# A change to a kernel

A Trainium2 kernel in raw Bass. Each change is traced through the code before it is run; then its result is given, and at the end why.

## The inputs

From the reference program:

~~~python
kernel_name = 'mk_adaln_d2_jaxref_r8_f3e6c4'
~~~

The reference program's inputs, by name, type and shape:

~~~text
L0_attn_x: float32 [1, 2048, 256]
L0_attn_Wq: float32 [256, 256]
L0_attn_Wk: float32 [256, 16]
L0_attn_Wv: float32 [256, 16]
L0_attn_Wo: float32 [256, 256]
L0_attn_bo: float32 [256]
L0_ffn_gate_weight: float32 [8, 256]
L0_ffn_wi: float32 [8, 256, 1024]
L0_ffn_wo: float32 [8, 1024, 256]
L0_c: float32 [1, 256]
L0_wmod: float32 [256, 1536]
L1_attn_W_in: float32 [256, 768]
L1_attn_b_in: float32 [768]
L1_attn_W_out: float32 [256, 256]
L1_attn_b_out: float32 [256]
L1_attn_gamma: float32 [256]
L1_attn_beta: float32 [256]
L1_ffn_gate_w: float32 [8, 256]
L1_ffn_w1: float32 [8, 512, 256]
L1_ffn_w2: float32 [8, 256, 512]
L1_ffn_w3: float32 [8, 512, 256]
L1_c: float32 [1, 256]
L1_wmod: float32 [256, 1536]
~~~

## The kernel

This version passes the check below. Parts that the changes do not touch are left out, as marked.

~~~python
import concourse.bass as bass
from concourse import mybir
from contextlib import ExitStack
FP = mybir.dt.float32
BF = mybir.dt.bfloat16
U32 = mybir.dt.uint32
ALU = mybir.AluOpType
ACT = mybir.ActivationFunctionType
AX = mybir.AxisListType
P = 128
T = 2048
D = 256
NT = T // P
KH = D // P
H, HD = 16, 16
GH = 4
NG = H // GH
QC = 512
NC = T // QC
TQ = QC // P
MODS = 6
SA, CA, GA, SB, CB, GB = range(MODS)
EPS = 1e-5
NEG = -1e30
E = 8
F0, CAP = 1024, 320
F1 = 512
BLK = 128
NB = (2 * T + E * (BLK - 1)) // BLK
# ... lines 30 to 33 left out
ROT = 64
class Named:
    pass
def bcast(ap, n):
    return ap.unsqueeze(1).to_broadcast([ap.shape[0], n, ap.shape[1]])
def last_bcast(ap, n):
    return ap.unsqueeze(2).to_broadcast([ap.shape[0], ap.shape[1], n])
def stepper(eng, sem, count):
    def step(ins):
        count[0] += 1
        ins.then_inc(sem, 1)
        eng.wait_ge(sem, count[0])
    return step
# ... lines 47 to 51 left out
        last = nc.vector.bn_stats(k.stats[:, i, :], k.x[:, i, :])
    step(last)
    for i in tiles:
        last = nc.vector.bn_aggr(k.mv[:, i, :], k.stats[:, i, :])
# ... lines 56 to 60 left out
    last = nc.vector.bn_stats(k.stats[:, i, :], k.x[:, i, :])
# ... lines 62 to 72 left out
def ln_apply(nc, dve, step, k, q, scale, shift, rstd_ready, h_ready):
# ... lines 74 to 76 left out
        last = nc.vector.tensor_scalar(k.h[:, i, :], k.x[:, i, :], k.mv[:, i, 0:1], k.rstd[:, i:i + 1],
                                       ALU.subtract, ALU.mult)
# ... lines 79 to 81 left out
    nc.vector.tensor_tensor(hq, hq, bcast(shift, TQ), ALU.add).then_inc(h_ready, 1)
def ln_bias(nc, dve, k, q, rstd_ready, bias_ready):
# ... lines 84 to 86 left out
    nc.vector.scalar_tensor_tensor(k.nbias[:, s], k.mv[:, s, 0], -1.0, k.rstd[:, s],
                                   ALU.mult, ALU.mult).then_inc(bias_ready, 1)
def ln_normal(nc, act, k, q, bias_ready, norm_ready):
    act.wait_ge(bias_ready, q + 1)
    for i in range(TQ * q, TQ * (q + 1)):
        last = nc.scalar.activation(k.h[:, i, :], k.x[:, i, :], ACT.Identity, bias=k.nbias[:, i:i + 1],
                                    scale=k.rstd[:, i:i + 1])
    last.then_inc(norm_ready, 1)
def ln_modulate(nc, dve, step, k, q, scale, shift, norm_ready, h_ready):
    dve.wait_ge(norm_ready, q + 1)
    hq = quarter(k.h, q)
    step(nc.vector.tensor_tensor(hq, hq, bcast(scale, TQ), ALU.mult))
    nc.vector.tensor_tensor(hq, hq, bcast(shift, TQ), ALU.add).then_inc(h_ready, 1)
def transpose_quarter(nc, k, src, q, banks):
    out = []
    for half in range(KH):
# ... lines 103 to 181 left out
def phase_front(nc, k, a, sem, sb):
# ... lines 183 to 190 left out
    ctx = ExitStack()
    with ctx:
# ... lines 193 to 201 left out
        wmod = sb("wmod", [P, KH, MODS * D])
        modcol = sb("modcol", [P, 2, KH])
        rest = sb("rest", [P, 3, QC])
        gate_mag, gate_sgn = sb("gate_mag", [P, D]), sb("gate_sgn", [P, D])
        xh = k.h[:, 0:2 * TQ, :].rearrange("p (s i) d -> p s i d", s=2)
        hT = k.h[:, 2 * TQ:4 * TQ, :].rearrange("p i d -> p (i d)").rearrange("p (s t n) -> p s t n", s=2, t=KH)
# ... lines 208 to 220 left out
        inv = sb("inv_sum", [P, 2, H])
# ... lines 222 to 232 left out
        tp_done, hT_ready, pj_done, part_done = sem("f_tp_done"), sem("f_hT_ready"), sem("f_pj_done"), sem("f_part_done")
# ... lines 234 to 248 left out
        def _(pe):
# ... lines 250 to 252 left out
            def turn(c):
                pe.wait_ge(xh_ready, c + 1)
                if c:
                    pe.wait_ge(hT_ready, 2 * c)
# ... lines 257 to 261 left out
            def project(c, j):
                pe.wait_ge(hT_ready, 2 * c + 2)
# ... lines 264 to 276 left out
            def vals(r, c):
                free(r)
                pe.wait_ge(hT_ready, 2 * c + 2)
# ... lines 280 to 284 left out
            def mod_rows(r, n):
                free(r)
                pe.wait_ge(wmod_in[1], 16)
                for t in range(KH):
                    last = nc.tensor.matmul(bank(r)[:, 0:D], silu_c[:, t, :], wmod[:, t, D * n:D * (n + 1)],
                                            start=(t == 0), stop=(t == KH - 1))
                last.then_inc(ring_done, 1)
# ... lines 292 to 297 left out
            def maxima_product(dst, s, hs, qt, ck, w):
                c, g = groups[s]
                for j in range(4):
                    q0 = P * (qt % TQ) + 32 * j
                    last = nc.tensor.matmul(dst[32 * j:32 * (j + 1), :], qs[0:KROWS, c, GH * g + hs, q0:q0 + 32],
                                            ks[0:KROWS, QC * ck:QC * ck + w], start=True, stop=True,
                                            tile_position=(0, 32 * j))
# ... lines 305 to 355 left out
            def values(u):
# ... lines 357 to 365 left out
                for j in range(GH):
                    last = nc.tensor.matmul(ot[32 * j:32 * (j + 1), off:QC], vaug[:, kt, :],
                                            prob[:, u % 2, j, off:QC], start=(kt == 0), stop=(kt == TQ * (c + 1) - 1),
                                            tile_position=(0, 32 * j))
# ... lines 370 to 426 left out
        def _(act):
# ... lines 428 to 430 left out
            for layer, dst in enumerate((silu_c[:, :, :], k.mod[:, 1, GB, :].rearrange("p (t n) -> p t n", t=KH))):
                nc.scalar.activation(dst, last_bcast(c_col[:, layer, :], P), ACT.Silu).then_inc(silu_done, 1)
            def copy_turned(c):
                if c >= 2:
                    act.wait_ge(ring_done, at[("V", c - 2)] + 1)
                for half in range(KH):
                    act.wait_ge(tp_done, 2 * c + half + 1)
                    nc.scalar.activation(hT[:, c % 2, half, :], sc[0][:, half, :], ACT.Identity,
                                         bias=modcol[:, 0, half:half + 1], scale=modcol[:, 1, half:half + 1]).then_inc(hT_ready, 1)
            def piece(c, step, j):
# ... lines 441 to 444 left out
                else:
                    if c >= 2:
                        act.wait_ge(spilled[step], 16 * (c - 1))
                    nc.scalar.copy(parts[:, c % 2, step, j, :], pj[j]).then_inc(part_done, 1)
            def copy_mod(r, n):
                act.wait_ge(ring_done, r + 1)
                nc.scalar.copy(k.mod[:, 0, n, :], bank(r)[:, 0:D]).then_inc(ring_used[r % RING], 1)
# ... lines 452 to 461 left out
            def copy_out(s):
# ... lines 463 to 465 left out
                nc.scalar.copy(oT[c][:, g, :], ot[:, :]).then_inc(o_copied, 1)
# ... lines 467 to 473 left out
            for c in range(NC):
# ... lines 475 to 478 left out
                if c < BY_DVE:
                    for j in range(2):
                        act.wait_ge(rest_done, 4 * c + j + 1)
                        nc.scalar.copy(parts[:, c % 2, 1, j, :], rest[:, j, :]).then_inc(part_done, 1)
# ... lines 483 to 492 left out
            for u, (s, kt) in enumerate(units):
# ... lines 494 to 497 left out
                for pair in range(2):
                    h = place[("E", u, pair)]
                    act.wait_ge(s_done, h + 1)
                    nc.scalar.activation(prob[:, u % 2, 2 * pair:2 * pair + 2, off:QC], sc[h % 2][:, :, off:QC],
# ... lines 502 to 510 left out
        def _(dve):
            step = stepper(dve, k.dve_step, k.dve_steps)
# ... lines 513 to 515 left out
            def normal(c):
# ... lines 517 to 519 left out
                for i in range(TQ):
                    n = TQ * c + i
                    last = nc.vector.tensor_scalar(xh[:, c % 2, i, :], k.x[:, n, :], k.mv[:, n, 0:1], k.rstd[:, n:n + 1],
                                                   ALU.subtract, ALU.mult)
# ... lines 524 to 531 left out
            def gate_row(m):
                have(m)
                gate = k.mod[:, 0, m, :]
                step(nc.vector.tensor_scalar(gate_sgn[:, :], gate, 0.0, 2.0, ALU.is_ge, ALU.mult))
                step(nc.vector.scalar_tensor_tensor(gate_mag[:, :], gate, -1.0, gate, ALU.mult, ALU.max))
                step(nc.vector.tensor_scalar_max(gate_mag[:, :], gate_mag[:, :], 0.25))
                step(nc.vector.scalar_tensor_tensor(gate, gate_sgn[:, :], -1.0, gate_mag[:, :], ALU.add, ALU.mult))
            def scale_row(m):
                have(m)
                step(nc.vector.tensor_scalar_add(k.mod[:, 0, m, :], k.mod[:, 0, m, :], 1.0))
            def maxima(r, n):
# ... lines 543 to 545 left out
                w = (t + 1) * P if ck == c else QC
                dve.wait_ge(ring_done, r + 1)
                if ck == c:
                    nc.vector.tensor_tensor_reduce(unread[:, r % RING, 0:w], bank(r)[:, 0:w], causal[:, QC - w:QC], 1.0, NEG,
# ... lines 550 to 552 left out
                if n + 1 == upto[s]:
# ... lines 554 to 558 left out
                    step(nc.vector.tensor_tensor(m2[:, 1, :, :], mneg[:, :, :], m2[:, 0, :, :], ALU.subtract))
                    nc.vector.transpose(m2t[:, s, :], m2[:, :, :, :].rearrange("p s h t -> p (s h t)")).then_inc(rows_ready, 1)
            def normalise(r, i):
                dve.wait_ge(ring_done, r + 1)
                heads = bank(r)[:, :].rearrange("p (h d) -> p h d", d=32)
                step(nc.vector.reciprocal(inv[:, i % 2, :], heads[:, :, HD]))
                nc.vector.tensor_tensor(on[:, i % 2, :].rearrange("p (h d) -> p h d", d=HD), heads[:, :, 0:HD],
                                        last_bcast(inv[:, i % 2, :], HD), ALU.mult).then_inc(ring_used[r % RING], 1)
# ... lines 567 to 582 left out
            def split(c):
                for j in range(2):
                    dve.wait_ge(part_done, pieces_before(c) + j + 1)
                    nc.vector.tensor_tensor(rest[:, j, :], pj[j], parts[:, c % 2, 0, j, :], ALU.subtract).then_inc(rest_done, 1)
                kc = ks[:, QC * c:QC * (c + 1)]
                dve.wait_ge(part_done, pieces_before(c) + 3)
                nc.vector.scalar_tensor_tensor(rest[:, 2, :], kc, kpart[:, 1:2], pj[2], ALU.mult, ALU.add).then_inc(rest_done, 1)
                for j in range(2):
                    dve.wait_ge(part_done, pieces_before(c) + 3 + j + 1)
                    nc.vector.tensor_tensor(parts[:, c % 2, 2, j, :], rest[:, j, :], parts[:, c % 2, 1, j, :],
                                            ALU.subtract).then_inc(low_done, 1)
# ... lines 594 to 613 left out
            for u in range(NU):
# ... lines 615 to 617 left out
                if u == NU - 6:
                    scale_row(CB)
                    gate_row(GB)
# ... lines 621 to 626 left out
        def _(sp):
# ... lines 628 to 632 left out
            sp.dma_start(wmod[:, :, 0:2 * D], wm[:, :, 0:2 * D]).then_inc(wmod_in[0], 16)
# ... lines 634 to 639 left out
            sp.dma_start(wmod[:, :, 2 * D:MODS * D], wm[:, :, 2 * D:MODS * D]).then_inc(wmod_in[1], 16)
# ... lines 641 to 649 left out
            def load_queries(c, h0, h1, landed):
                for part in range(3):
                    sp.wait_ge(spilled[part], 16 * (c + 1))
                src = k.q_dram[c, :, :, :].rearrange("s (d h) n -> (s d) (h n)", d=HD)[:, QC * h0:QC * h1]
                dst = qs[:, c, :, :].rearrange("r h n -> r (h n)")[:, QC * h0:QC * h1]
# ... lines 655 to 673 left out
        def _(pool):
            step = stepper(pool, pool_step, [0])
            nc.gpsimd.memset(k.mhalf[:, :], -0.5).then_inc(half_set, 1)
            step(nc.gpsimd.memset(k.ident[:, :], 0.0))
            nc.gpsimd.affine_select(out=k.ident[:, :], in_=k.ident[:, :], compare_op=ALU.not_equal, fill=1.0,
# ... lines 679 to 683 left out
            nc.gpsimd.tensor_scalar(minus[:, 0, :], k.ident[:, :], -1.0, None, ALU.mult).then_inc(minus_set, 1)
            for n in range(1, 3):
                nc.gpsimd.tensor_scalar(minus[:, n, :], k.ident[:, :], kpart[:, n:n + 1], None, ALU.mult).then_inc(minus_set, 1)
# ... lines 687 to 693 left out
            nc.gpsimd.affine_select(out=causal[:, QC - P:QC], in_=causal[:, QC - P:QC], compare_op=ALU.is_ge, fill=NEG,
# ... lines 695 to 699 left out
            def fold_gate():
# ... lines 701 to 703 left out
                for t in range(KH):
                    nc.gpsimd.tensor_tensor(wo[:, t, :], wo[:, t, :], k.mod[:, 0, GA, :], ALU.mult).then_inc(wo_ready, 1)
                nc.gpsimd.tensor_tensor(bo[:, :], bo[:, :], k.mod[:, 0, GA, :], ALU.mult).then_inc(done, 1)
                pool.wait_ge(done, 1)
            def add_bias(c):
                nc.gpsimd.tensor_tensor(quarter(k.x, c), quarter(k.x, c), bcast(bo[:, :], TQ), ALU.add).then_inc(bias_added, 1)
# ... lines 710 to 712 left out
            def rstd2(n):
                c = done_order[n]
                pool.wait_ge(var2_ready, n + 1)
                s_ = slice(TQ * c, TQ * (c + 1))
                nc.gpsimd.tensor_tensor(k.rstd[:, s_], k.var[:, s_], k.mhalf[:, s_], ALU.pow).then_inc(rstd2_ready, 1)
            for u, (s, kt) in enumerate(units):
# ... lines 719 to 724 left out
                if u in diags:
                    off = (kt - TQ * groups[s][0]) * P
                    for pair in range(2):
                        pool.wait_ge(e_done, place[("E", u, pair)] + 1)
                        block_ = prob[:, u % 2, 2 * pair:2 * pair + 2, off:off + P]
                        nc.gpsimd.affine_select(out=block_, in_=block_, compare_op=ALU.is_ge, fill=0.0, base=0,
# ... lines 731 to 749 left out
SLOT_TILES = [(0, P), (P, P), (2 * P, CAP - 2 * P)]
NS0 = E * len(SLOT_TILES)
# ... lines 752 to 757 left out
            in_offset=bass.IndirectOffsetOnAxis(ap=k.tok0[0:rn, b:b + 1], axis=0)).then_inc(k.rows0_in[s], 16)
def phase_router0(nc, k, a, sem):
    NST = len(SLOT_TILES)
    ctx = ExitStack()
    with ctx:
        def sb(name, shape, dt=FP):
            return ctx.enter_context(nc.sbuf_tensor("r0_" + name, shape, dt))
        def psum(name, shape):
# ... lines 766 to 775 stand in the diff
        upper = sb("upper", [P, 1])
        cont, pri, one_hot = sb("cont", [P, E, NT]), sb("pri", [P, NT, E]), sb("one_hot", [P, NT, E])
        chosen = sb("chosen", [P, NT, E], BF)
        ex, weight = sb("ex", [P, NT, E]), sb("weight", [P, NT])
        tot, run, rank = sb("tot", [P, E, NT]), sb("run", [P, E, NT]), sb("rank", [P, NT, E])
        sel, hi2, pos, blk = sb("sel", [P, NT]), sb("hi2", [P, NT]), sb("pos", [P, NT]), sb("blk", [P, NT])
        full, sel_i = sb("full", [P, NT]), sb("sel_i", [P, NT], mybir.dt.int32)
        at_pos, at_blk = sb("at_pos", [P, NT, P], BF), sb("at_blk", [P, NT, NS0], BF)
        code = sb("code", [P, NT, 5, NS0], BF)
        w_part, w_left = sb("w_part", [P, 3, NT], BF), sb("w_left", [P, 2, NT])
# ... lines 786 to 796 stand in the diff
        rows_done, mod_ready = sem("r0_rows_done"), sem("r0_mod_ready")
        block = ctx.enter_context(nc.Block())
        @block.sync
        def _(sp):
            with nc.allow_non_contiguous_dma(reason="2048 numbers, off the critical path"):
                for t in range(KH):
                    sp.dma_start(gT[:, t, :], a.L0_ffn_gate_weight[:, P * t:P * (t + 1)].rearrange("e p -> p e")).then_inc(gate_in, 16)
            load_weights0(sp, k, a, 0, 0)
            sp.dma_start(wmod[:, :, :], a.L1_wmod.rearrange("(t p) n -> p t n", p=P)).then_inc(wmod_in, 16)
            hv = k.h_rows.rearrange("(i p) d -> p i d", p=P)
            for q in range(NC):
                sp.wait_ge(h_ready, q + 1)
                sp.dma_start(hv[:, TQ * q:TQ * (q + 1), :], quarter(k.h, q)).then_inc(kept_h, 16)
            xv = k.sum0[0:T, :].rearrange("(i p) d -> p i d", p=P)
            for q in range(NC):
                sp.dma_start(xv[:, TQ * q:TQ * (q + 1), :], quarter(k.x, q)).then_inc(kept_x, 16)
            load_weights0(sp, k, a, 1, 1)
            load_mix(sp, k, a)
            sp.wait_ge(kept_x, 16 * NC)
# ... lines 816 to 835 stand in the diff
                if q >= 2:
                    pe.wait_ge(hT_ready, 2 * (q - 1))
# ... lines 838 to 897 stand in the diff
                act.wait_ge(rows_done, n + 1)
                nc.scalar.copy(k.mod[:, 1, 2 * n:2 * n + 2, :].rearrange("p m d -> p (m d)"),
                               tp[n // 2][n % 2][:, :]).then_inc(mod_ready, 1)
        @block.vector
        def _(dve):
            step = stepper(dve, k.dve_step, k.dve_steps)
            tt, ts, stt = nc.vector.tensor_tensor, nc.vector.tensor_scalar, nc.vector.scalar_tensor_tensor
            step(nc.vector.memset(cont[:, :, :], 1.0))
            step(nc.vector.memset(cont[:, :, 0], 0.0))
            for q in range(NC):
                ln_bias(nc, dve, k, q, None, bias_ready)
            for q in range(NC):
                ln_modulate(nc, dve, step, k, q, k.mod[:, 0, CB, :], k.mod[:, 0, SB, :], norm_ready, h_ready)
            dve.wait_ge(iota_ready, 8)
            step(ts(upper[:, :], tok1[:, :], 64.5, None, ALU.is_gt))
            dve.wait_ge(log_done, NC)
            step(nc.vector.tensor_copy(logits[:, :, :], plog[:, :, :]))
            step(nc.vector.reduce_max(best[:, :], logits[:, :, :], AX.X))
            step(tt(pri[:, :, :], logits[:, :, :], last_bcast(best[:, :], E), ALU.is_equal))
            tt(diff[:, :, :], logits[:, :, :], last_bcast(best[:, :], E), ALU.subtract).then_inc(diff_ready, 1)
            step(tt(pri[:, :, :], pri[:, :, :], bcast(desc[:, :], NT), ALU.mult))
            step(nc.vector.reduce_max(best[:, :], pri[:, :, :], AX.X))
            step(tt(one_hot[:, :, :], bcast(desc[:, :], NT), last_bcast(best[:, :], E), ALU.is_equal))
            nc.vector.tensor_copy(chosen[:, :, :], one_hot[:, :, :]).then_inc(chosen_ready, 1)
# ... lines 922 to 927 stand in the diff
            step(nc.vector.tensor_tensor_scan(run[:, :, :].rearrange(flat), cont[:, :, :].rearrange(flat),
                                              tot[:, :, :].rearrange(flat), 0.0, ALU.mult, ALU.add))
            step(tt(tot[:, :, :], run[:, :, :], tot[:, :, :], ALU.subtract))
            step(tt(rank[:, :, :], tot[:, :, :].rearrange("p e i -> p i e"), prank[:, :, :], ALU.add))
            step(tt(rank[:, :, :], rank[:, :, :], one_hot[:, :, :], ALU.mult))
            step(nc.vector.reduce_sum(sel[:, :], rank[:, :, :], AX.X))
            step(nc.vector.tensor_copy(sel_i[:, :], sel[:, :]))
            step(ts(sel_i[:, :], sel_i[:, :], 7, None, ALU.arith_shift_right))
            step(nc.vector.tensor_copy(hi2[:, :], sel_i[:, :]))
            step(ts(full[:, :], sel[:, :], float(CAP), float(4 * NS0), ALU.is_ge, ALU.mult))
            step(stt(blk[:, :], best[:, :], -float(NST), hi2[:, :], ALU.mult, ALU.add))
            step(stt(blk[:, :], full[:, :], float(NST * E), blk[:, :], ALU.add, ALU.add))
            step(stt(pos[:, :], hi2[:, :], -float(P), sel[:, :], ALU.mult, ALU.add))
# ... lines 941 to 962 stand in the diff
            step(ts(taken[:, :, :], slot[:, :, :], 0.5, None, ALU.is_gt))
            step(ts(row[:, :, NST - 1], row[:, :, NST - 1], 2.0, upper[:, 0:1], ALU.mult, ALU.add))
            step(tt(row[:, :, :], row[:, :, :], iota_empty[:, :, :], ALU.subtract))
            step(tt(row[:, :, :], row[:, :, :], taken[:, :, :], ALU.mult))
# ... lines 967 to 984 stand in the diff
                nc.gpsimd.iota(out, pattern=pattern, base=base, channel_multiplier=each,
                               allow_small_or_imprecise_dtypes=True).then_inc(iota_ready, 1)
            numbers(desc[:, :], [[-1, E]], E, 0)
            numbers(iota_b[:, :], [[1, NS0]], 0, 0)
            numbers(iota_pos[:, :], [[1, P]], 0, 0)
            numbers(iota_hi[:, :], [[1, NT]], 0, 0)
            numbers(tok1[:, :], [[0, 1]], 1, 1)
            for r in range(NST - 1):
                numbers(iota_empty[:, :, r], [[2 * P, E]], T + P * r, 1)
            numbers(iota_empty[:, :, NST - 1], [[P, E]], 2 * (T + 2 * P * E), 1)
# ... lines 995 to 998 left out
def phase_experts0(nc, k, a, sem):
    NI = F0 // P
    RT = SLOT_TILES
    NST = len(RT)
    ctx = ExitStack()
    with ctx:
        pt = [ctx.enter_context(nc.psum_tensor(f"p5_t{t}", [P, CAP], FP)) for t in range(KH)]
        ph = [ctx.enter_context(nc.psum_tensor(f"p5_h{s}", [P, CAP], FP)) for s in range(2)]
        po = [ctx.enter_context(nc.psum_tensor(f"p5_o{s}", [P, D], FP)) for s in range(2)]
# ... lines 1008 to 1013 stand in the diff
        unread = ctx.enter_context(nc.sbuf_tensor("unread0", [P, 1], FP))
        slot_free = sem("p5_slot_free")
        t_done = sem("p5_t_done")
        rowsT_ready = sem("p5_rowsT_ready")
        h_done = sem("p5_h_done")
        gelu_done = sem("p5_gelu_done")
        o_done = sem("p5_o_done")
# ... lines 1021 to 1031 left out
        def _(pe):
            def transposes(i, s):
                e = 2 * i + s
                pe.wait_ge(k.rows0_in[s], i * 16 * NST + 16 * NST)
                if not (type(e) is int and e == 0):
                    pe.wait_ge(rowsT_ready, e)
                for t in range(KH):
                    for r, (r0, rn) in enumerate(RT):
                        last = nc.tensor.transpose(pt[t][:, r0:r0 + rn], rows[0:rn, s, r, P * t:P * (t + 1)],
                                                   k.ident[0:rn, 0:rn])
                last.then_inc(t_done, 1)
            def expert(i, s, more):
# ... lines 1044 to 1055 left out
                for r, (r0, rn) in enumerate(RT):
                    b = (3 * s + r) % 2
                    pe.wait_ge(o_copied, e * 3 + r + 1)
                    for n in range(NI):
# ... lines 1060 to 1062 left out
                        else:
                            for t in range(KH):
                                last = nc.tensor.matmul(po[b][rn * t:rn * (t + 1), 0:P], mid[:, n, r0:r0 + rn],
                                                        wo[:, s, n, P * t:P * (t + 1)], start=(n == 0),
                                                        stop=(n == NI - 1), tile_position=(0, rn * t))
# ... lines 1068 to 1076 left out
        def _(act):
            nc.scalar.activation(unread[:, :], k.rstd[:, 0:1], ACT.Gelu).then_inc(gelu_done, 1)
            act.sem_inc(gelu_done, 1)
            with act.Fori(0, E // 2) as i:
                for s in range(2):
                    e = 2 * i + s
                    act.wait_ge(t_done, e + 1)
                    nc.scalar.copy(rowsT[:, s, 0, :], pt[0][:, :])
                    nc.scalar.copy(rowsT[:, s, 1, :], pt[1][:, :]).then_inc(rowsT_ready, 1)
                    for n in range(NI):
                        act.wait_ge(h_done, e * NI + n + 1)
                        nc.scalar.activation(mid[:, n, :], ph[n % 2][:, :], ACT.Gelu).then_inc(gelu_done, 1)
        @block.vector
        def _(dve):
            dve.sem_inc(o_copied, 2)
            for t in range(KH):
                rn = RT[2][1]
# ... lines 1094 to 1099 stand in the diff
                    dve.wait_ge(stored[s], 16 * NST * (e // 2))
                for r, (r0, rn) in enumerate(RT):
                    b = NST * e + r
                    dve.wait_ge(o_done, b + 1)
                    width, gate = (D, k.mod[:, 0, GB, :]) if rn == P else (P, gb2[:, :])
                    nc.vector.scalar_tensor_tensor(outr[:, s, r, 0:width], po[(3 * s + r) % 2][:, 0:width],
                                                   k.w0[:, b:b + 1], gate, ALU.mult, ALU.mult).then_inc(o_copied, 1)
        @block.gpsimd
        def _(pool):
            for e in range(E):
# ... lines 1110 to 1113 left out
                for r, (r0, rn) in enumerate(RT):
                    b = NST * e + r
# ... lines 1116 to 1120 left out
            for s in range(2):
                pool.wait_ge(stored[s], 16 * NST * (E // 2))
def phase_router1(nc, k, a, sem):
    ctx = ExitStack()
    L = "r1_"
    gate_w = a.L1_ffn_gate_w
    with ctx:
        def sb(name, shape, dt=FP):
            return ctx.enter_context(nc.sbuf_tensor(L + name, shape, dt))
        tp = [[ctx.enter_context(nc.psum_tensor(f"{L}tp{s}{t}", [P, QC], FP)) for t in range(KH)] for s in range(2)]
        plog = ctx.enter_context(nc.psum_tensor(L + "plog", [P, NT, E], FP))
        prank = ctx.enter_context(nc.psum_tensor(L + "prank", [P, NT, E], FP))
        ptot = ctx.enter_context(nc.psum_tensor(L + "ptot", [P, NT, E], FP))
        gT = sb("gT", [P, KH, E])
        hT = k.hT1[:, :].rearrange("p (s t n) -> p s t n", s=2, t=KH)
        plT = ctx.enter_context(nc.psum_tensor(L + "plT", [P, QC], FP))
        lT = sb("lT", [P, 2, QC])
        logits = sb("logits", [P, NT, E])
# ... lines 1139 to 1159 left out
        pos = sb("pos", [P, 2, NT])
        blk_of = sb("blk_of", [P, 2, NT])
        pos_i = sb("pos_i", [P, NT], mybir.dt.int32)
        iota_pos = sb("iota_pos", [P, BLK])
# ... lines 1164 to 1166 left out
        at_pos = k.at_pos
# ... lines 1168 to 1172 left out
        inv = sb("inv", [P, 2, NB])
# ... lines 1174 to 1180 left out
        bias_ready = sem(L + "bias_ready")
        norm_ready = sem(L + "norm_ready")
# ... lines 1183 to 1185 left out
        hT_ready = sem(L + "hT_ready")
        lT_done = sem(L + "lT_done")
        lT_ready = sem(L + "lT_ready")
        log_done = sem(L + "log_done")
# ... lines 1190 to 1198 left out
        def _(sp):
            with nc.allow_non_contiguous_dma(reason="2048 numbers, off the critical path"):
                for t in range(KH):
                    sp.dma_start(gT[:, t, :], gate_w[:, P * t:P * (t + 1)].rearrange("e p -> p e")).then_inc(gate_in, 16)
# ... lines 1203 to 1217 left out
        def _(pe):
            def turn_weights(e):
                s = e % 2
                pe.wait_ge(raw_in[s], 48 * (e // 2 + 1))
                for m in range(3):
# ... lines 1223 to 1225 left out
                    for half in range(2):
                        for j in range(4):
                            if m < 2:
                                src = raw[:, s, m, D * j + P * half:D * j + P * (half + 1)]
                            else:
                                f0 = F1 * (j % 2) + P * (2 * half + j // 2)
                                src = raw[:, s, 2, f0:f0 + P]
                            last = nc.tensor.transpose(tp[n % 2][half][:, P * j:P * (j + 1)], src, k.ident[:, :])
                    last.then_inc(w_done, 1)
            def logit(q):
                pe.wait_ge(hT_ready, 2 * q + 2)
                if q >= 1:
                    pe.wait_ge(lT_ready, q)
                for t in range(KH):
                    last = nc.tensor.matmul(plT[0:E, :], gT[:, t, :], hT[:, q % 2, t, :],
                                            start=(t == 0), stop=(t == KH - 1))
                last.then_inc(lT_done, 1)
            def turn_logit(q):
                pe.wait_ge(lT_ready, q + 1)
                for i in range(TQ):
                    last = nc.tensor.transpose(plog[:, TQ * q + i, :], lT[0:E, q % 2, P * i:P * (i + 1)],
                                               k.ident[0:E, 0:E])
                last.then_inc(log_done, 1)
            pe.wait_ge(gate_in, 16 * KH)
            for q in range(NC):
                pe.wait_ge(h_ready, q + 1)
                if q >= 2:
                    pe.wait_ge(hT_ready, 2 * (q - 1))
                if q == 2:
                    pe.wait_ge(w_copied, 6)
                for last in transpose_quarter(nc, k, k.h, q, tp[q % 2]):
                    last.then_inc(tp_done, 1)
                if q >= 1:
                    logit(q - 1)
                if q >= 2:
                    turn_logit(q - 2)
                if q == 1:
                    pe.wait_ge(hT_ready, 2 * (q + 1))
                    turn_weights(0)
            logit(NC - 1)
            turn_logit(NC - 2)
            turn_logit(NC - 1)
            pe.wait_ge(hT_ready, 2 * NC)
# ... lines 1269 to 1272 left out
            nc.tensor.matmul(prank[:, :, :].rearrange("p i e -> p (i e)"), k.before[:, :], rhs, start=True, stop=True)
# ... lines 1274 to 1278 left out
            pe.wait_ge(lT_ready, NC)
            for n in range(2 * NT):
                j, i = divmod(n, NT)
                last = nc.tensor.matmul(plT[:, 0:2 * NB], at_pos[:, j, i, :],
# ... lines 1283 to 1288 left out
        def _(act):
            def copy_weights(e):
                for m in range(3):
                    act.wait_ge(w_done, 3 * e + m + 1)
                    for half in range(2):
                        nc.scalar.copy(k.w1T[:, e, m, 512 * half:512 * (half + 1)],
                                       tp[(3 * e + m) % 2][half][:, :]).then_inc(w_copied, 1)
            ln_normal(nc, act, k, 0, bias_ready, norm_ready)
            ln_normal(nc, act, k, 1, bias_ready, norm_ready)
            def copy_logit(q):
                act.wait_ge(lT_done, q + 1)
                if q >= 2:
                    act.wait_ge(log_done, q - 1)
                nc.scalar.copy(lT[0:E, q % 2, :], plT[0:E, :]).then_inc(lT_ready, 1)
            for q in range(NC):
                if q >= 2:
                    act.wait_ge(lT_done, q - 1)
                for half in range(KH):
                    act.wait_ge(tp_done, 2 * q + half + 1)
                    nc.scalar.copy(hT[:, q % 2, half, :], tp[q % 2][half][:, :]).then_inc(hT_ready, 1)
                if q + 2 < NC:
                    ln_normal(nc, act, k, q + 2, bias_ready, norm_ready)
                if q >= 1:
                    copy_logit(q - 1)
                if q == 1:
                    copy_weights(0)
            copy_logit(NC - 1)
# ... lines 1316 to 1323 left out
        def _(dve):
            step = stepper(dve, k.dve_step, k.dve_steps)
            tt, ts = nc.vector.tensor_tensor, nc.vector.tensor_scalar
# ... lines 1327 to 1329 left out
            for q in range(NC):
                ln_bias(nc, dve, k, q, None, bias_ready)
            for q in range(NC):
                ln_modulate(nc, dve, step, k, q, k.mod[:, 1, CB, :], k.mod[:, 1, SB, :], norm_ready, h_ready)
            dve.wait_ge(log_done, NC)
            dve.wait_ge(iota_ready, 6)
            step(ts(tok1[:, :], tok[:, 0:1], 1.0, None, ALU.add))
            step(nc.vector.tensor_copy(logits[:, :, :], plog[:, :, :]))
            for i in range(NT):
                last = nc.vector.max(top[:, i, :], logits[:, i, :])
            step(last)
            for i in range(NT):
                last = nc.vector.max_index(top_i[:, i, :], top[:, i, :], logits[:, i, :])
            step(last)
            step(nc.vector.tensor_copy(top_f[:, :, :], top_i[:, :, 0:2]))
            for j in range(KSEL):
                step(tt(one_hot[j][:, :, :], bcast(iota_e[:, :], NT), last_bcast(top_f[:, :, j], E), ALU.is_equal))
# ... lines 1347 to 1349 left out
            for j in range(KSEL):
                step(tt(tmp[j][:, :, :], logits[:, :, :], last_bcast(top[:, :, j], E), ALU.subtract))
# ... lines 1352 to 1357 left out
            step(tt(tot[:, :, :], run[:, :, :], tot[:, :, :], ALU.subtract))
            step(tt(rank[:, :, :], tot[:, :, :].rearrange("p e i -> p i e"), prank[:, :, :], ALU.add))
            step(ts(blk[0][:, :], run[:, :, NT - 1], float(BLK - 1), None, ALU.add))
            step(nc.vector.tensor_copy(cnt_i[:, :], blk[0][:, :]))
            step(ts(cnt_i[:, :], cnt_i[:, :], 7, None, ALU.arith_shift_right))
# ... lines 1363 to 1365 left out
            step(tt(blk[2][:, :], blk[1][:, :], blk[0][:, :], ALU.subtract))
            step(ts(blk[2][:, :], blk[2][:, :], float(BLK), None, ALU.mult))
            step(tt(rank[:, :, :], rank[:, :, :], bcast(blk[2][:, :], NT), ALU.add))
            for j in range(2):
# ... lines 1370 to 1372 left out
                step(ts(pos_i[:, :], pos_i[:, :], 7, None, ALU.arith_shift_right))
                step(nc.vector.tensor_copy(blk_of[:, j, :], pos_i[:, :]))
                step(nc.vector.scalar_tensor_tensor(pos[:, j, :], blk_of[:, j, :], -float(BLK), small[j][:, :],
# ... lines 1376 to 1407 left out
            code, taken, row = dec
# ... lines 1409 to 1441 left out
def phase_mix(nc, k, a, sem):
    ctx = ExitStack()
    with ctx:
        def sb(name, shape, dt=FP):
            return ctx.enter_context(nc.sbuf_tensor("m_" + name, shape, dt))
        def ps(name, shape):
            return ctx.enter_context(nc.psum_tensor("m_" + name, shape, FP))
        R2 = 2 * ROT
        tp = [ps(f"tp{t}", [P, QC]) for t in range(KH)]
# ... lines 1451 to 1485 left out
        bias_ready, normal_x = sem("m_bias_ready"), sem("m_normal_x")
# ... lines 1487 to 1493 left out
        prod_ready, norm_ready = sem("m_prod_ready"), sem("m_norm_ready")
# ... lines 1495 to 1508 left out
        def _(pool):
# ... lines 1510 to 1522 left out
            def token_weights(q):
                pool.wait_ge(norm_ready, 2 * TQ * (q + 1))
# ... lines 1525 to 1558 left out
        def _(dve):
# ... lines 1560 to 1573 left out
            def products(i):
                keys, values = pk[i % 2][:, :], vals[:, i % 2, :]
                dve.wait_ge(v_done, i + 1)
                if i >= 2:
                    dve.wait_ge(norm_ready, 2 * (i - 1))
                nc.vector.tensor_copy(values, pv[i % 2][:, :]).then_inc(vals_ready, 1)
                dve.wait_ge(vals_ready, i + 1)
                dve.wait_ge(norm_ready, 2 * i + 1)
# ... lines 1582 to 1593 left out
            gate = k.mod[:, 1, GA, :]
# ... lines 1595 to 1618 left out
            for i in range(TQ, NT):
                products(i)
                if i == 2 * TQ - 1:
                    tt(w_out[:, :, :], w_out[:, :, :], bcast(gate, KH), ALU.mult).then_inc(wout_ready, 1)
                    tt(b_out[:, :], b_out[:, :], gate, ALU.mult).then_inc(wout_ready, 1)
                    nc.vector.tensor_copy(bq_rep[:, :, :], last_bcast(bq[:, :], P)).then_inc(wout_ready, 1)
# ... lines 1625 to 1635 left out
            tt(out[:, :, 1], A_sum[:, :], A_dif[:, :], ALU.subtract).then_inc(Arow_ready, 1)
# ... lines 1637 to 1646 left out
            for i in range(NT):
                if i % TQ == 0:
                    q = i // TQ
                    dve.wait_ge(hb_ready, q + 1)
                    tt(quarter(k.x, q), quarter(k.x, q), bcast(b_all[:, :], TQ), ALU.add).then_inc(sum_ready, 1)
# ... lines 1652 to 1661 left out
        def _(act):
# ... lines 1663 to 1666 left out
            def turned(q):
                for half in range(KH):
                    act.wait_ge(tp_done, 2 * q + half + 1)
                    nc.scalar.activation(xnT[:, half, QC * q:QC * (q + 1)], tp[half][:, :], ACT.Identity,
                                         bias=k.beta[:, half:half + 1], scale=k.gamma[:, half:half + 1]).then_inc(xnT_ready, 1)
            def squares(i):
                for s in range(2):
# ... lines 1674 to 1678 left out
                    if n >= 4:
                        act.wait_ge(norm_ready, n - 3)
                    nc.scalar.activation(sq[:, n % 4, :], vals[:, i % 2, :] if s else pk[i % 2][:, :], ACT.Square,
                                         accum_out=norm2[:, i, s:s + 1]).then_inc(norm_ready, 1)
            act.wait_ge(weights_in, 16 * MIX_LOADS)
            act.wait_ge(q_done, 1)
            nc.scalar.copy(wqT[:, :, :].rearrange("p t n -> p (t n)"), pwc[:, :]).then_inc(wqT_ready, 1)
# ... lines 1686 to 1705 left out
        def _(pe):
# ... lines 1707 to 1766 left out
            pe.wait_ge(norm_ready, 2 * NT)
# ... lines 1768 to 1774 left out
def phase_experts1(nc, k, a, sem, out):
    FT = F1 // P
    ctx = ExitStack()
    with ctx:
# ... lines 1779 to 1781 left out
        py = [ctx.enter_context(nc.psum_tensor(f"e1_y{s}", [P, D], FP)) for s in range(2)]
        pw = ctx.enter_context(nc.psum_tensor("e1_w", [P, 3, NB], FP))
        w_row = ctx.enter_context(nc.sbuf_tensor("w_row", [P, NB], FP))
        w_part = ctx.enter_context(nc.sbuf_tensor("w_part", [P, NB], FP))
# ... lines 1786 to 1870 left out
        def _(act):
            def rows(i, s):
                b = 2 * i + s
                act.wait_ge(t_done, b + 1)
                nc.scalar.copy(xT[:, s, :, :], px[:, :, :]).then_inc(xT_ready, 1)
# ... lines 1876 to 1881 left out
            def gate_weights(i, s):
                e = act.value_load(k.block_expert[0:1, bass.ds(2 * i + s, 1)], min_val=0, max_val=E - 1)
                nc.scalar.copy(wg[:, s, :], k.w1T[:, e, 0, :]).then_inc(wg_ready, 1)
# ... lines 1885 to 1902 left out
        def _(dve):
            def gate(b):
# ... lines 1905 to 1923 left out
            nc.vector.tensor_copy(w_part[:, :], pw[:, 2, :]).then_inc(w_step, 1)
            dve.wait_ge(w_step, 1)
            nc.vector.tensor_tensor(w_part[:, :], w_part[:, :], pw[:, 1, :], ALU.add).then_inc(w_step, 1)
            dve.wait_ge(w_step, 2)
            nc.vector.tensor_tensor(w_row[:, :], w_part[:, :], pw[:, 0, :], ALU.add).then_inc(w_step, 1)
# ... lines 1929 to 1996 left out
def build(nc, a, out, upto=99):
    ctx = ExitStack()
    with ctx:
        def sem(name):
            return ctx.enter_context(nc.semaphore(name))
# ... lines 2002 to 2005 left out
        def sbuf(stack, name, shape, dt=FP):
            return stack.enter_context(nc.sbuf_tensor("k_" + name, shape, dt))
# ... lines 2008 to 2011 left out
        k.dve_step = sem("dve_step")
        k.dve_steps = [0]
# ... lines 2014 to 2018 left out
        k.mod = sbuf(ctx, "mod", [P, 2, MODS, D])
# ... lines 2020 to 2023 left out
        k.weight = sbuf(ctx, "weight", [P, 2, NT])
        k.block_expert = sbuf(ctx, "block_expert", [P, NB], U32)
        k.ident = sbuf(ctx, "ident", [P, P])
        k.ident_bf = sbuf(ctx, "ident_bf", [P, P], BF)
        k.maskq = sbuf(ctx, "maskq", [P, P], BF)
        k.before = sbuf(ctx, "before", [P, P], BF)
# ... lines 2030 to 2072 left out
def consts():
# ... lines 2074 to 2080 left out
    inv = (np.float32(1.0) / np.float32(10000.0) ** (np.arange(0, 2 * ROT, 2, dtype=np.float32)
# ... lines 2082 to 2108 left out
~~~

## The check

Each version is built for the chip and then run in the instruction-level simulator with its race detector on. The run must end, and the outputs must be finite and agree with the reference within bounds. A version can fail by a data race, a semaphore race, a deadlock, NaN or inf, wrong values, a read of memory that it has not written, or a refusal by the build. The simulator fills memory that was never written with NaN and refuses most reads of bytes that still belong to an earlier tile. The race detector takes semaphore waits and drains, with what follows from them, as order. Queue order serves between TensorE's matmuls and transposes, except in the row-tile case below; on another engine it does not order a compute instruction's write after an earlier compute instruction's read, whatever the distance. It also counts as data races, when nothing orders them, two engines on one PSUM bank and 32-partition quadrant, reads included; two matmuls from different row tiles of one tiling mode into one bank and quadrant; and two Pool instructions in which different Q7 cores both read or both write the same 16 partitions, the cores being counted from each operand's start partition. A wait on an engine's compute instruction covers its earlier compute instructions. Most reads of SBUF or PSUM bytes last written under another tensor's name are refused, padding included.

## Change 1, to the kernel above

~~~diff
--- before.py
+++ after.py
@@ -766,10 +766,8 @@
             return ctx.enter_context(nc.psum_tensor("r0_" + name, shape, FP))
         tp = [[psum(f"tp{s}{t}", [P, QC]) for t in range(KH)] for s in range(2)]
         plog, prank, ptot = psum("plog", [P, NT, E]), psum("prank", [P, NT, E]), psum("ptot", [P, NT, E])
-        plT = psum("plT", [P, QC])
-        inv_lo = {0: plT, 2: tp[1][1]}
-        inv_hi = {0: plog, 2: prank}
-        gT, hT, lT = sb("gT", [P, KH, E]), sb("hT", [P, 2, KH, QC]), sb("lT", [P, 2, QC])
+        pinv, pinv_w = psum("pinv", [P, 2, E, NST]), tp[1][1]
+        gT, hT = sb("gT", [P, KH, E]), sb("hT", [P, 2, KH, QC])
         logits, best, diff = sb("logits", [P, NT, E]), sb("best", [P, NT]), sb("diff", [P, NT, E])
         desc, iota_pos, iota_b = sb("desc", [P, E]), sb("iota_pos", [P, P]), sb("iota_b", [P, NS0])
         iota_hi, iota_empty, tok1 = sb("iota_hi", [P, NT]), sb("iota_empty", [P, E, NST]), sb("tok1", [P, 1])
@@ -786,11 +784,10 @@
         inv = sb("inv", [P, 5, E, NST])
         slot, taken, row = sb("slot", [P, E, NST]), sb("taken", [P, E, NST]), sb("row", [P, E, NST])
         wmod = sb("wmod", [P, KH, MODS * D])
-        gate_mag, gate_sgn = sb("gate_mag", [P, 2, D]), sb("gate_sgn", [P, 2, D])
         gate_in, wmod_in, kept_x, kept_h = sem("r0_gate_in"), sem("r0_wmod_in"), sem("r0_kept_x"), sem("r0_kept_h")
         bias_ready, norm_ready, h_ready = sem("r0_bias_ready"), sem("r0_norm_ready"), sem("r0_h_ready")
         tp_done, hT_ready = sem("r0_tp_done"), sem("r0_hT_ready")
-        lT_done, lT_ready, log_done = sem("r0_lT_done"), sem("r0_lT_ready"), sem("r0_log_done")
+        log_done = sem("r0_log_done")
         iota_ready, chosen_ready, diff_ready, exp_done = sem("r0_iota_ready"), sem("r0_chosen_ready"), sem("r0_diff_ready"), sem("r0_exp_done")
         rank_done, pos_ready, code_ready = sem("r0_rank_done"), sem("r0_pos_ready"), sem("r0_code_ready")
         tok_done, weight_done, tok_ready = sem("r0_tok_done"), sem("r0_weight_done"), sem("r0_tok_ready")
@@ -816,20 +813,18 @@
             sp.wait_ge(gate_in, 16 * KH)
         @block.tensor
         def _(pe):
-            def logit(q):
+            def logits(q):
                 pe.wait_ge(hT_ready, 2 * q + 2)
-                if q >= 1:
-                    pe.wait_ge(lT_ready, q)
+                for i in range(TQ):
+                    for t in range(KH):
+                        last = nc.tensor.matmul(plog[:, TQ * q + i, :], hT[:, q % 2, t, P * i:P * (i + 1)], gT[:, t, :],
+                                                start=(t == 0), stop=(t == KH - 1))
+                last.then_inc(log_done, 1)
+            def mod_rows(n):
                 for t in range(KH):
-                    last = nc.tensor.matmul(plT[0:E, :], gT[:, t, :], hT[:, q % 2, t, :],
-                                            start=(t == 0), stop=(t == KH - 1))
-                last.then_inc(lT_done, 1)
-            def turn_logit(q):
-                pe.wait_ge(lT_ready, q + 1)
-                for i in range(TQ):
-                    last = nc.tensor.transpose(plog[:, TQ * q + i, :], lT[0:E, q % 2, P * i:P * (i + 1)],
-                                               k.ident[0:E, 0:E])
-                last.then_inc(log_done, 1)
+                    last = nc.tensor.matmul(tp[n // 2][n % 2][:, :], k.mod[:, 1, GB, P * t:P * (t + 1)],
+                                            wmod[:, t, QC * n:QC * (n + 1)], start=(t == 0), stop=(t == KH - 1))
+                last.then_inc(rows_done, 1)
             pe.wait_ge(gate_in, 16 * KH)
             for q in range(NC):
                 pe.wait_ge(h_ready, q + 1)
@@ -838,60 +833,43 @@
                 for last in transpose_quarter(nc, k, k.h, q, tp[q % 2]):
                     last.then_inc(tp_done, 1)
                 if q >= 1:
-                    logit(q - 1)
-                if q >= 2:
-                    turn_logit(q - 2)
-            logit(NC - 1)
-            turn_logit(NC - 2)
-            turn_logit(NC - 1)
+                    logits(q - 1)
+            logits(NC - 1)
             pe.wait_ge(wmod_in, 16)
-            pe.wait_ge(hT_ready, 2 * NC)
-            for n in range(3):
-                for t in range(KH):
-                    last = nc.tensor.matmul(tp[n // 2][n % 2][:, :], k.mod[:, 1, GB, P * t:P * (t + 1)],
-                                            wmod[:, t, QC * n:QC * (n + 1)], start=(t == 0), stop=(t == KH - 1))
-                last.then_inc(rows_done, 1)
+            mod_rows(0)
             pe.wait_ge(chosen_ready, 1)
             rhs = chosen[:, :, :].rearrange("p i e -> p (i e)")
             nc.tensor.matmul(prank[:, :, :].rearrange("p i e -> p (i e)"), k.before[:, :], rhs, start=True, stop=True)
             nc.tensor.matmul(ptot[:, :, :].rearrange("p i e -> p (i e)"), k.ones_bf[:, :], rhs,
                              start=True, stop=True).then_inc(rank_done, 1)
-            def invert(c0, c1):
-                lo = inv_lo[c0][:, 0:NS0 * (c1 - c0)]
-                hi = inv_hi[c0][:, :, :].rearrange("p i e -> p (i e)")[64:128, 0:E * (c1 - c0)].rearrange("p (c e) -> p c e", c=c1 - c0)
-                for i in range(NT):
-                    rhs = code[:, i, c0:c1, :]
-                    nc.tensor.matmul(lo, at_pos[:, i, :], rhs.rearrange("p c b -> p (c b)"),
-                                     start=(i == 0), stop=(i == NT - 1))
-                    last = nc.tensor.matmul(hi, at_pos[:, i, 0:64],
-                                            rhs.rearrange("p c (e r) -> p c e r", r=NST)[:, :, :, NST - 1],
-                                            start=(i == 0), stop=(i == NT - 1), tile_position=(0, 64))
-                return last
-            pe.wait_ge(lT_ready, NC)
-            pe.wait_ge(pos_ready, 1)
-            invert(0, 2).then_inc(tok_done, 1)
+            mod_rows(1)
+            mod_rows(2)
+            def invert(out, c0, c1, i):
+                return nc.tensor.matmul(out, at_pos[:, i, :], code[:, i, c0:c1, :].rearrange("p c b -> p (c b)"),
+                                        start=(i == 0), stop=(i == NT - 1))
+            for i in range(NT):
+                if i % (NT // 2) == 0:
+                    pe.wait_ge(pos_ready, i // (NT // 2) + 1)
+                last = invert(pinv[:, :, :, :].rearrange("p c e r -> p (c e r)"), 0, 2, i)
+            last.then_inc(tok_done, 1)
             pe.wait_ge(code_ready, 1)
-            invert(2, 5).then_inc(weight_done, 1)
+            for i in range(NT):
+                last = invert(pinv_w[:, 0:3 * NS0], 2, 5, i)
+            last.then_inc(weight_done, 1)
         @block.scalar
         def _(act):
-            ln_normal(nc, act, k, 0, bias_ready, norm_ready)
-            ln_normal(nc, act, k, 1, bias_ready, norm_ready)
-            def copy_logit(q):
-                act.wait_ge(lT_done, q + 1)
-                if q >= 2:
-                    act.wait_ge(log_done, q - 1)
-                nc.scalar.copy(lT[0:E, q % 2, :], plT[0:E, :]).then_inc(lT_ready, 1)
-            for q in range(NC):
-                if q >= 2:
-                    act.wait_ge(lT_done, q - 1)
+            def turned(q):
                 for half in range(KH):
                     act.wait_ge(tp_done, 2 * q + half + 1)
+                    if half == 0 and q >= 2:
+                        act.wait_ge(log_done, q - 1)
                     nc.scalar.copy(hT[:, q % 2, half, :], tp[q % 2][half][:, :]).then_inc(hT_ready, 1)
-                if q + 2 < NC:
-                    ln_normal(nc, act, k, q + 2, bias_ready, norm_ready)
-                if q >= 1:
-                    copy_logit(q - 1)
-            copy_logit(NC - 1)
+            for q in range(3):
+                ln_normal(nc, act, k, q, bias_ready, norm_ready)
+            turned(0)
+            ln_normal(nc, act, k, 3, bias_ready, norm_ready)
+            for q in range(1, NC):
+                turned(q)
             act.wait_ge(diff_ready, 1)
             nc.scalar.activation(ex[:, :, :], diff[:, :, :], ACT.Exp).then_inc(exp_done, 1)
             for n in range(3):
@@ -922,6 +900,8 @@
             dve.wait_ge(exp_done, 1)
             step(nc.vector.reduce_sum(weight[:, :], ex[:, :, :], AX.X))
             step(nc.vector.reciprocal(weight[:, :], weight[:, :]))
+            step(nc.vector.tensor_copy(w_part[:, 0, :], weight[:, :]))
+            step(tt(w_left[:, 0, :], weight[:, :], w_part[:, 0, :], ALU.subtract))
             dve.wait_ge(rank_done, 1)
             step(nc.vector.tensor_copy(tot[:, :, :], ptot[:, :, :].rearrange("p i e -> p e i")))
             flat = "p e i -> p (e i)"
@@ -941,22 +921,22 @@
             step(tt(at_blk[:, :, :], bcast(iota_b[:, :], NT), last_bcast(blk[:, :], NS0), ALU.is_equal))
             step(ts(code[:, :, 0, :], at_blk[:, :, :], tok1[:, 0:1], None, ALU.mult))
             step(tt(code[:, :, 1, :], at_blk[:, :, :], last_bcast(iota_hi[:, :], NS0), ALU.mult))
-            tt(at_pos[:, :, :], bcast(iota_pos[:, :], NT), last_bcast(pos[:, :], P), ALU.is_equal).then_inc(pos_ready, 1)
-            step(nc.vector.tensor_copy(w_part[:, 0, :], weight[:, :]))
-            step(tt(w_left[:, 0, :], weight[:, :], w_part[:, 0, :], ALU.subtract))
+            for half in range(2):
+                some = slice(NT // 2 * half, NT // 2 * (half + 1))
+                tt(at_pos[:, some, :], bcast(iota_pos[:, :], NT // 2), last_bcast(pos[:, some], P),
+                   ALU.is_equal).then_inc(pos_ready, 1)
             step(nc.vector.tensor_copy(w_part[:, 1, :], w_left[:, 0, :]))
             step(tt(w_left[:, 1, :], w_left[:, 0, :], w_part[:, 1, :], ALU.subtract))
             step(nc.vector.tensor_copy(w_part[:, 2, :], w_left[:, 1, :]))
             for n in range(3):
                 last = tt(code[:, :, 2 + n, :], at_blk[:, :, :], last_bcast(w_part[:, n, :], NS0), ALU.mult)
             last.then_inc(code_ready, 1)
-            def read(c0, c1):
-                lo = inv_lo[c0][:, 0:NS0 * (c1 - c0)].rearrange("p (c e r) -> p c e r", c=c1 - c0, e=E)
-                hi = inv_hi[c0][:, :, :].rearrange("p i e -> p (i e)")[64:128, 0:E * (c1 - c0)].rearrange("p (c e) -> p c e", c=c1 - c0)
-                step(nc.vector.tensor_copy(inv[:, c0:c1, :, :], lo))
-                step(nc.vector.tensor_copy(inv[64:128, c0:c1, :, NST - 1], hi))
+            def read(lo, c0, c1):
+                nc.vector.tensor_copy(inv[:, c0:c1, :, 0:NST - 1], lo[:, :, :, 0:NST - 1])
+                nc.vector.tensor_copy(inv[0:64, c0:c1, :, NST - 1], lo[0:64, :, :, NST - 1])
+                step(nc.vector.tensor_copy(inv[64:128, c0:c1, :, NST - 1], lo[0:64, :, :, NST - 1]))
             dve.wait_ge(tok_done, 1)
-            read(0, 2)
+            read(pinv[:, :, :, :], 0, 2)
             step(stt(slot[:, :, :], inv[:, 1, :, :], float(P), inv[:, 0, :, :], ALU.mult, ALU.add))
             step(ts(row[:, :, :], slot[:, :, :], -1.0, 0.0, ALU.add, ALU.max))
             nc.vector.tensor_copy(k.tok0[:, :], row[:, :, :].rearrange("p e r -> p (e r)")).then_inc(tok_ready, 1)
@@ -967,18 +947,11 @@
             step(tt(row[:, :, :], row[:, :, :], iota_empty[:, :, :], ALU.add))
             step(nc.vector.tensor_copy(k.row0[:, :], row[:, :, :].rearrange("p e r -> p (e r)")))
             dve.wait_ge(weight_done, 1)
-            read(2, 5)
+            read(pinv_w[:, 0:3 * NS0].rearrange("p (c e r) -> p c e r", c=3, e=E), 2, 5)
             step(tt(inv[:, 2, :, :], inv[:, 2, :, :], inv[:, 3, :, :], ALU.add))
             step(tt(k.w0[:, :], inv[:, 2, :, :].rearrange("p e r -> p (e r)"),
                     inv[:, 4, :, :].rearrange("p e r -> p (e r)"), ALU.add))
             dve.wait_ge(mod_ready, 3)
-            m = k.mod[:, 1, :, :].rearrange("p (b m) d -> p b m d", b=2)
-            gate = m[:, :, 2, :]
-            step(nc.vector.tensor_scalar_add(m[:, :, 1, :], m[:, :, 1, :], 1.0))
-            step(ts(gate_sgn[:, :, :], gate, 0.0, 2.0, ALU.is_ge, ALU.mult))
-            step(stt(gate_mag[:, :, :], gate, -1.0, gate, ALU.mult, ALU.max))
-            step(nc.vector.tensor_scalar_max(gate_mag[:, :, :], gate_mag[:, :, :], 0.25))
-            step(stt(gate, gate_sgn[:, :, :], -1.0, gate_mag[:, :, :], ALU.add, ALU.mult))
         @block.gpsimd
         def _(pool):
             def numbers(out, pattern, base, each):
@@ -1008,6 +981,8 @@
         wi, wo, rows = k.wi, k.wo_e, k.rows0
         gb2 = ctx.enter_context(nc.sbuf_tensor("gb2", [P, P], FP))
         gb_ready = sem("p5_gb_ready")
+        gate_mag = ctx.enter_context(nc.sbuf_tensor("gate_mag", [P, 2, D], FP))
+        gate_sgn = ctx.enter_context(nc.sbuf_tensor("gate_sgn", [P, 2, D], FP))
         rowsT = ctx.enter_context(nc.sbuf_tensor("rowsT0", [P, 2, KH, CAP], FP))
         mid = ctx.enter_context(nc.sbuf_tensor("mid0", [P, NI, CAP], FP))
         outr = ctx.enter_context(nc.sbuf_tensor("outr0", [P, 2, 3, D], FP))
@@ -1094,6 +1069,14 @@
                 nc.vector.tensor_copy(gb2[rn * t:rn * (t + 1), :],
                                       k.mod[rn * t:rn * (t + 1), 0, GB, P * t:P * (t + 1)]).then_inc(gb_ready, 1)
             dve.wait_ge(gb_ready, KH)
+            step = stepper(dve, k.dve_step, k.dve_steps)
+            m = k.mod[:, 1, :, :].rearrange("p (b m) d -> p b m d", b=2)
+            gate = m[:, :, 2, :]
+            step(nc.vector.tensor_scalar_add(m[:, :, 1, :], m[:, :, 1, :], 1.0))
+            step(nc.vector.tensor_scalar(gate_sgn[:, :, :], gate, 0.0, 2.0, ALU.is_ge, ALU.mult))
+            step(nc.vector.scalar_tensor_tensor(gate_mag[:, :, :], gate, -1.0, gate, ALU.mult, ALU.max))
+            step(nc.vector.tensor_scalar_max(gate_mag[:, :, :], gate_mag[:, :, :], 0.25))
+            step(nc.vector.scalar_tensor_tensor(gate, gate_sgn[:, :, :], -1.0, gate_mag[:, :, :], ALU.add, ALU.mult))
             for e in range(E):
                 s = e % 2
                 if e >= 2:
~~~

### Trace

1. Hunks in the diff's order.
- PSUM: `plT`, `inv_lo`, `inv_hi` go. `pinv` [128, 2, 8, 3] arrives, and `pinv_w` is `tp[1][1]`. SBUF `lT` goes.
- `gate_mag`, `gate_sgn`, `lT_done` and `lT_ready` leave router0.
- PE: `logits(q)` writes `plog` directly, `mod_rows(n)` is split around the rank matmuls, and `invert` loses its second matmul on column tile 64. `pos_ready` now counts to 2.
- ACT: new order of `ln_normal` and `turned`, with a `log_done` wait.
- DVE: the split of `weight` moves earlier, `at_pos` is made in two halves, `read` uses three copies, and the gate arithmetic moves to experts0.
- experts0: two 2 KiB tensors and five stepped instructions.

2. PSUM space. `tp` takes four full 2 KiB banks. `plog`, `prank` and `ptot` are 512 B each and `pinv` is 192 B. Even at one bank apiece the total is eight banks, as before. If the small ones share a bank, does a writer meet a reader there? DVE reads `plog` before `chosen_ready`, `ptot` after `rank_done`, and `prank` before `pos_ready`. PE writes `prank` after `chosen_ready` and `pinv` after `pos_ready`, so both placements are ordered.

3. Logits. Out `plog[:, TQ * q + i, :]` is [128, 8]. The stationary operand is `hT[:, q % 2, t, P*i:P*(i+1)]` [128, 128] and the moving operand is `gT[:, t, :]` [128, 8]. The product is tokens by experts, contracted over d, which matches the old result after its transpose. Sixteen groups sit in one bank and each start clears that bank's written bits. Could that break an open group? t=0 is followed at once by t=1 of the same group, and finished groups keep their data because only bits are cleared (the Trainium skill, PSUM page). No group is cut. The local function `logits` hides the SBUF tensor inside the PE body only.

4. hT slots. `turned(2)` overwrites slot 0 after `log_done >= 1`, which is `logits(0)` done. `turned(3)` overwrites slot 1 after `log_done >= 2`, which is `logits(1)` done. The wait stands at half 0 and the second half follows it in the same stream. `logits(0)` waits for `hT_ready` 2 and `logits(3)` for 8. The increment sits on the last of eight matmuls, and matmuls complete in order.

5. tp slots and progress.
- PE at q=0 needs h_ready 1, which needs norm_ready 1 from `ln_normal(0)`, the first ACT work. The biases for all quarters come first on DVE.
- ACT `turned(0)` needs tp_done 1 and 2.
- PE at q=1 transposes into `tp[1]`, then `logits(0)` waits for hT_ready 2.
- PE at q=2 waits for hT_ready 2, transposes, then `logits(1)` needs 4. ACT `turned(1)` supplies it from tp_done 3 and 4, already given.
- `turned(2)` needs tp_done 5 and 6, and log_done 1. PE at q=3 needs hT_ready 4 and h_ready 4. `ln_normal(3)` stands ahead of `turned(1)`, so h_ready 4 does not depend on `turned(1)`.
- `turned(3)` needs tp_done 7 and 8, and log_done 2. Both precede `logits(2)` and `logits(3)`.
No cycle appears.

6. `pe.wait_ge(hT_ready, 2 * NC)` was removed. Who now protects `tp` from `mod_rows` and `pinv_w`? `logits(NC - 1)` waits for `2 * 3 + 2` = 8, the same value, so every ACT read of `tp` is over. `lT_ready, NC` guarded `plT`, which no longer exists.

7. mod_rows. n=0,1,2 write `tp[0][0]`, `tp[0][1]` and `tp[1][0]`. `pinv_w` is `tp[1][1]`, which none of them uses, so the ACT copies there do not meet it. The ACT copy n=2 overwrites slots 4 and 5 of layer 1, and slot 5 (GB) is the stationary operand. It waits for rows_done 3, which is after the last matmul that reads it; copies 0 and 1 touch slots 0 to 3. PE now waits for `chosen_ready` between rows 0 and 1. DVE reaches that increment without waiting for ACT's exp or `rows_done`, so there is no cycle. ACT waits for diff_ready, then the rows. DVE waits for exp_done, then rank_done, which PE gives after rows 0.

8. Weight split. `w_part[:, 0, :]` follows the stepped reciprocal, and `w_left[:, 0, :]` follows the stepped copy. Later lines read both after waits. `weight` is not rewritten in the printed lines.

9. at_pos halves. `some` is 0:8, then 8:16, and both broadcasts give [128, 8, 128]. PE waits for pos_ready 1 at i=0 and 2 at i=8. Code channels 0 and 1 are stepped before the first increment. Both increments come from DVE instructions in order, so value 1 can only mean the first half. Neither half reads what the other writes.

10. invert. Group one writes 48 columns of `pinv` and group two 72 of `tp[1][1]`, each starting at i=0 and stopping at i=15, one group at a time. Column order is (c, e, r) with block number 3e+r, matching `iota_b` against `blk`. The removed matmul used `at_pos[:, i, 0:64]` on the r=2 columns, so its partition 64+p equals partition p of the full product. The new third copy puts `lo[0:64]` into `inv[64:128]`, giving the same numbers.

11. Is that shifted copy legal? Source is PSUM partitions 0..63 and destination SBUF 64..127. The Trainium skill's VectorE page judges the input's and the output's start quadrant separately and warns of hangs only for two SBUF inputs in different quadrants; here there is one PSUM input. Both starts are quadrant-aligned with 64 partitions. No stated rule forbids it, though the skill does not name this shift as measured.

12. Order in `read`. The three copies write disjoint bytes: r 0:2 on all partitions, r=2 low, r=2 high. Together they fill [128, c, 8, 3], so no NaN remains. `step` waits on the third, which covers the earlier two. PE may write `tp[1][1]` while DVE reads `pinv`, in a different bank. `weight_done` sits on the last matmul before the second `read`. The write to `row` after the `tok0` copy still has the stepped `taken` between.

13. Gate work in experts0. `dve.wait_ge(mod_ready, 3)` stays at router0's end, so layer 1's rows are written. The printed experts0 code uses only `k.mod[:, 0, GB, :]`, while the new work touches layer 1, read later by mix and router1. Views: m index 1 is CA and CB, index 2 is GA and GB. Every instruction steps on the persistent `k.dve_steps`. `gate_sgn` and `gate_mag` are written before they are read. The 4 KiB growth cannot be totalled from the printed lines. The names are bare like `gb2`, and whether the front's prefix differs lies in left-out lines.

14. Weighing. Counts, slots and banks all agree. The riskiest new access is the partition-shifted read of `lo[0:64, :, :, NST - 1]` into `inv[64:128, ...]`: `last.then_inc(tok_done, 1)` with `dve.wait_ge(tok_done, 1)` orders it, and its values equal the removed matmul's. The reuse of `tp[1][1]` is closed by the hT_ready wait of 8. The forecast is that the check will be passed.

Verdict before the run: it passes the check (chance of passing: 88 in 100).

### Result

The version passed the check. It also gave the right result on a Trainium2 chip.

## Why change 1 passed

A near version failed with a data race:

~~~text
RaceCondition: Single-core race (core 0)
WRITE(r0_inv) without proper synchronization with prior op WRITE(r0_inv) which is DVE instruction #1176, but this WRITE is only synchronized with DVE instructions through #1172.
Prior Instruction I-10921 : DVE TensorCopy wait:S[r0_tok_done]>=1 out=[dt.float32@r0_inv_set:[[120, 128], [1, 48]]] in=[dt.float32@r0_pinv_set:[[48, 128], [1, 48]]] 
Current Instruction I-10922 : DVE TensorCopy out=[dt.float32@r0_inv_set+7682:[[120, 64], [3, 16]]] in=[dt.float32@r0_pinv_set+2:[[48, 64], [3, 16]]]  update:S[dve_step]++1
~~~

From that version to this one:

~~~diff
--- before.py
+++ after.py
@@ -933,5 +933,6 @@
             last.then_inc(code_ready, 1)
             def read(lo, c0, c1):
-                nc.vector.tensor_copy(inv[:, c0:c1, :, :], lo)
+                nc.vector.tensor_copy(inv[:, c0:c1, :, 0:NST - 1], lo[:, :, :, 0:NST - 1])
+                nc.vector.tensor_copy(inv[0:64, c0:c1, :, NST - 1], lo[0:64, :, :, NST - 1])
                 step(nc.vector.tensor_copy(inv[64:128, c0:c1, :, NST - 1], lo[0:64, :, :, NST - 1]))
             dve.wait_ge(tok_done, 1)
~~~

In `read`, three DVE copies fill `inv` and only the last is stepped. It holds because they share no byte. The first writes `0:NST - 1` (r = 0, 1) on all partitions. The second writes r = 2 on 0 to 63, and the third writes r = 2 on 64 to 127. The wait on the third covers the earlier two before `slot` or the sum of `inv` reads them.

The near version's first copy took all of r: `nc.vector.tensor_copy(inv[:, c0:c1, :, :], lo)`, 48 elements on 128 partitions in the message. The next copy rewrote r = 2 on 64 partitions (step 3, count 16). The message names the pair, I-10921 and I-10922, both on DVE, synchronised only through #1172. Its rule: queue order alone does not order two overlapping DVE writes. The split removes the overlap, so no wait is needed between the copies.

The removed `hi` matmul is replaced soundly. It used `at_pos[:, i, 0:64]`, so its results for partitions 64 to 127 equal rows 0 to 63 of the full product. The passing kernel before the change also wrote those bytes twice, but each of its two copies was inside `step`.

The trace in hindsight. The forecast was right. Step 12 decided it: "The three copies write disjoint bytes", with the wait on the third covering all. Step 14 ranks the partition-shifted copy as riskiest. The near version had that copy too and raced on the overlapping write instead, which step 12 had closed. The result settles step 11's doubt for this case, by the chip run as well as the simulator. It also settles step 13's doubts about space and the bare names, which rested on left-out lines: the build accepted both. Recounted, the 48 and 72 columns, `hT_ready` 8 and the eight banks at one apiece agree with the code.

To carry over. When consecutive DVE writes to one tensor share a single wait at the end, work out each one's partitions and elements: they must be disjoint, or a wait or an explicit drain must stand between the overlapping ones.
